# A change to a kernel

A Trainium2 kernel in raw Bass. Each change is traced through the code before it is run; then its result is given, and at the end why.

## The inputs

The reference program's inputs, by name, type and shape:

~~~text
x: float32 [8, 256, 128]
ctx_1024: float32 [8, 256, 128]
mask_BxSxS2_bf1: bool [8, 256, 256]
L0_attn_mem: float32 [64, 128]
L0_attn_wq: float32 [128, 128]
L0_attn_wk: float32 [128, 128]
L0_attn_wv: float32 [128, 128]
L0_attn_wo: float32 [128, 128]
L0_attn_w1: float32 [512, 128]
L0_attn_b1: float32 [512]
L0_attn_w2: float32 [128, 512]
L0_attn_b2: float32 [128]
L0_attn_lin1: float32 [128, 128]
L0_attn_lin2: float32 [128, 128]
L0_attn_alpha: float32 []
L0_attn_theta: float32 []
L0_xattn_wq: float32 [128, 128]
L0_xattn_bq: float32 [128]
L0_xattn_wk: float32 [128, 128]
L0_xattn_bk: float32 [128]
L0_xattn_wv: float32 [128, 128]
L0_xattn_bv: float32 [128]
L0_xattn_wo: float32 [128, 128]
L0_xattn_bo: float32 [128]
L0_ffn_router_w: float32 [8, 128]
L0_ffn_w1: float32 [8, 128, 512]
L0_ffn_w2: float32 [8, 512, 128]
L1_attn_W_Q: float32 [128, 128]
L1_attn_W_K: float32 [128, 128]
L1_attn_W_V: float32 [128, 128]
L1_xattn_igate_w: float32 [8, 384]
L1_xattn_igate_b: float32 [8]
L1_xattn_fgate_w: float32 [8, 384]
L1_xattn_fgate_b: float32 [8]
L1_xattn_out_w: float32 [128]
L1_ffn_gate_w: float32 [8, 128]
L1_ffn_gate_b: float32 [8]
L1_ffn_expert_w: float32 [8, 128, 128]
L1_ffn_expert_b: float32 [8, 128]
~~~

## The kernel

This version passes the check below. Parts that the changes do not touch are left out, as marked.

~~~python
from contextlib import ExitStack
import concourse.bass as bass
from concourse import mybir
F32 = mybir.dt.float32
BF16 = mybir.dt.bfloat16
U8 = mybir.dt.uint8
U32 = mybir.dt.uint32
ALU = mybir.AluOpType
ACT = mybir.ActivationFunctionType
AX = mybir.AxisListType
P = 128
B, S, D = 8, 256, 128
NB = 2
STEPS = B // NB
T = NB * S
NC = T // P
QC = S // P
M = 64
KW = M + S
HID = 512
FC = HID // P
# ... lines 22 to 25 left out
E = 8
# ... lines 27 to 39 left out
class Signal:
    def __init__(self, sem, per=1, primed=0, extra=0):
        self.sem, self.per, self.primed, self.extra = sem, per, primed, extra
    def count(self, step):
        return self.per + (self.extra if is_first(step) else 0)
    def at(self, step, n=None):
        n = self.count(step) if n is None else n
        return self.sem, self.before(step)[1] + n
    def before(self, step):
        return self.sem, step * self.per + self.primed + (0 if is_first(step) else self.extra)
    def prime(self, eng):
        eng.sem_inc(self.sem, self.primed)
def is_first(step):
    return isinstance(step, int) and step == 0
# ... lines 54 to 59 left out
    def link(self, ins, apart=None):
        self.n += 1
        ins.then_inc(self.links.sem, 1)
        if apart:
            wait_apart(self.eng, apart, *self.links.at(self.step, self.n))
        else:
            self.eng.wait_ge(*self.links.at(self.step, self.n))
# ... lines 67 to 74 left out
def decoder_kernel(nc, a, out, parts_dram):
    with ExitStack() as ctx:
        def sb(name, shape, dt=F32, scope=ctx):
            return scope.enter_context(nc.sbuf_tensor(name, shape, dt))
        def signal(name, per=1, primed=0, extra=0):
            return Signal(ctx.enter_context(nc.semaphore(name)), per, primed, extra)
        bank = [ctx.enter_context(nc.psum_tensor(f"bank{i}", [P, 512], F32)) for i in range(8)]
# ... lines 82 to 85 left out
        w1T_new = sb("w1T_new", [P, HID])
        w2T_new = sb("w2T_new", [P, FC, P])
        b1 = sb("b1", [P, FC])
# ... lines 89 to 93 left out
        moe_w1 = sb("moe_w1", [P, E, HID])
# ... lines 95 to 106 left out
        ident = sb("ident", [P, P])
# ... lines 108 to 116 left out
        row_sel = sb("row_sel", [96, P], BF16)
# ... lines 118 to 120 left out
        seen = sb("seen", [P, E])
# ... lines 122 to 125 left out
        hT = sb("hT", [P, FC, T + M])
        first_loaded = signal("first_loaded")
        load_w = signal("load_w")
# ... lines 129 to 131 left out
        masks_made = signal("masks_made", 11)
        sums_zero = signal("sums_zero")
        dve_pro = signal("dve_pro", 3)
# ... lines 135 to 144 left out
        k_copied_too = signal("k_copied_too", 2)
        NU = NB * QC
        MU_C = NB * H2
        scores_a = signal("scores_a", NU, extra=1)
        max_a = signal("max_a", NU, extra=1)
        exp_a = signal("exp_a", NU, extra=1)
        norm_a = signal("norm_a", NU, extra=1)
        pT_a = signal("pT_a", NU, extra=1)
        pTa_copied = signal("pTa_copied", NU, extra=1)
        pTb_copied = signal("pTb_copied", NU, extra=1)
        pv_a = signal("pv_a", NU, extra=1)
        oT_copied = signal("oT_copied", 1, extra=1)
# ... lines 157 to 175 stand in the diff
        SR = 2 * DH1 * len(TERMS)
        ones16 = sb("ones16", [NB * H2, S])
        neg_pm = sb("neg_pm", [96, 2, S], BF16)
        fb_parts = sb("fb_parts", [96, E * P], BF16)
        stacks = ExitStack()
        q_stack = sb("q_stack", [SR, H1 // 2, T], BF16, scope=stacks)
        k_stack = sb("k_stack", [SR, H1 // 2, 2, T], BF16, scope=stacks)
        v_aug = sb("v_aug", [P, NC, H1, 32], scope=stacks)
        neg_max = sb("neg_max", [96, 2, S], BF16, scope=stacks)
        x_in = sb("x_in", [P, NC, P], scope=stacks)
        xT_in = sb("xT_in", [P, T], scope=stacks)
        ctxT = sb("ctxT", [P, T], scope=stacks)
# ... lines 188 to 326 left out
        dve_c1 = counted_on(dve_a, 28)
# ... lines 328 to 331 left out
        scope_a = ExitStack()
        xin = sb("xin", [P, NB, KW], scope=scope_a)
        xtok = sb("xtok", [P, NC + 1, P], scope=scope_a)
        qT_mem = sb("qT_mem", [P, M], scope=scope_a)
        kpad = sb("kpad", [P, H0, NB, KW], scope=scope_a)
        stats = sb("stats", [P, 2, 16], scope=scope_a)
        oT = sb("oT", [P, T + M], scope=scope_a)
        vT_mem = sb("vT_mem", [P, M], scope=scope_a)
        eT = sb("eT", [P, T + M], scope=scope_a)
        etok = sb("etok", [P, NC + 1, P], scope=scope_a)
        w1T = sb("w1T", [P, HID], scope=scope_a)
        w2 = sb("w2", [P, HID], scope=scope_a)
        w2T = sb("w2T", [P, FC, P], scope=scope_a)
        no_rows = sb("no_rows", [P, SLOTS], scope=scope_a)
# ... lines 346 to 355 stand in the diff
        probs = sb("probs", [P, 2, H0, KB], scope=stage)
        probsT_a = sb("probsT_a", [P, 2, H0 * P], scope=stage)
        probsT_b = sb("probsT_b", [WIN, 2, H0 * P], scope=stage)
        stage.close()
        stage = ExitStack()
        th = sb("th", [P, 2, HID], scope=stage)
        ht = sb("ht", [P, 2, HID], scope=stage)
        sl = sb("sl", [P, 2, HID], scope=stage)
        dz = sb("dz", [P, 2, HID], scope=stage)
        stage.close()
        scope_a.close()
        scope_b = ExitStack()
        Xm = sb("Xm", [P, NC, P], scope=scope_b)
# ... lines 369 to 464 left out
        gi, gf, gl, cs, ga, pm, gm = (hT[0:NB * H2, k, half * S:(half + 1) * S] for k in range(FC) for half in range(2) if (k, half) != (FC - 1, 1))
# ... lines 466 to 481 left out
        def chunks(i):
            return NC + (1 if is_first(i) else 0)
# ... lines 484 to 493 left out
            return bank[6 + n % 2]
        pe_first = {5: 0, 7: 1, 8: 2, 9: 3, 12: 4, 14: 5}
        act_first = {3: 0, 6: 1, 7: 2, 8: 3, 10: 4, 12: 5, 15: 6}
        dve_first = {0: 0, 5: 1, 8: 2, 10: 3, 14: 4}
        def k_bank(n):
            return bank[6 + n % 2] if n < 20 else bank[4 + n % 4]
        first_w = [(w[n][:], a[n]) for n in square[:3]] + [
            (xin[:, 0, 0:M], a["L0_attn_memT"]),
            (xin[:, 1, 0:M], a["L0_attn_memT"]),
        ]
        loads_w = [(w[n][:], a[n]) for n in square[3:]] + [
            (w1T[:], a["L0_attn_w1T"]), (w2[:], a["L0_attn_w2"]),
# ... lines 506 to 512 stand in the diff
        ]
        late_w = [
            (router[:], a["L0_ffn_router_wT"]),
            (moe_w1[:], a["L0_ffn_w1"].rearrange("e d f -> d e f")),
            (moe_w2[:], a["L0_ffn_w2"].rearrange("e (k p) d -> p e k d", p=P)),
            (x_bq[:], a["L0_xattn_bq"].unsqueeze(1)), (x_bk[:], a["L0_xattn_bk"].unsqueeze(1)),
            (x_bv_rows[:], a["L0_xattn_bv"].partition_broadcast(P)),
            (x_bo_rows[:], a["L0_xattn_bo"].partition_broadcast(P)),
            (out_w_rows[:], a["L1_xattn_out_w"].partition_broadcast(P)),
            (ffn_gw[:], a["L1_ffn_gate_wT"]),
            (ffn_gb_rows[:], a["L1_ffn_gate_b"].partition_broadcast(P)),
            (ffn_w[:], a["L1_ffn_expert_wT"]),
            (ffn_b[:], a["L1_ffn_expert_b"].rearrange("e o -> (e o)").unsqueeze(0)),
        ]
        for row, gate_name in ((0, "igate"), (32, "fgate")):
            for b in range(NB):
                r = slice(row + H2 * b, row + H2 * (b + 1))
                late_w.append((gates_b[r, :], a[f"L1_xattn_{gate_name}_b"].unsqueeze(1)))
                late_w.append((gates_w[:, b, :, r], a[f"L1_xattn_{gate_name}_wT"].rearrange("(j p) e -> p j e", p=P)))
        late_loaded = signal("late_loaded")
# ... lines 533 to 535 left out
        def _(sp):
            for dst, src in first_w:
                sp.dma_start(dst, src).then_inc(first_loaded.sem, 16)
            def load_xin(i):
                sp.dma_start(xin[:, :, M:KW], a["xT"][:, bass.ds(i * T, T)].rearrange("d (b t) -> d b t", b=NB)).then_inc(xin_loaded.sem, 16)
# ... lines 541 to 543 left out
            for dst, src in loads_w:
                sp.dma_start(dst, src).then_inc(load_w.sem, 16)
# ... lines 546 to 574 left out
            def stack_k(i):
                sp.wait_ge(*k_saved.at(i))
                for s in range(2):
                    for r, (_, part) in enumerate(TERMS):
                        lo = (2 * r + s) * DH1
                        sp.dma_start(k_stack[lo:lo + DH1, :, s, :], of_heads(0, part)[DH1 * s:DH1 * (s + 1)]).then_inc(k_stacked.sem, 16)
            def stack_q(i):
                for j in range(3):
                    sp.wait_ge(*q_saved[j].at(i))
                    for r in [r for r, term in enumerate(TERMS) if term[0] == j]:
                        sp.dma_start(q_stack[2 * DH1 * r:2 * DH1 * (r + 1)], of_heads(1, j)).then_inc(q_stacked.sem, 16)
# ... lines 586 to 618 left out
            def load_kpad2(i):
                for h in range(H2):
                    r = slice(DH2 * h, DH2 * h + DH2)
# ... lines 622 to 651 left out
        def _(pool):
# ... lines 653 to 658 left out
            pool.memset(ident[:], 0.0)
            pool.memset(window[:], 0.0)
            made.link(pool.memset(mem_mask[:], 0.0))
            select(made, ident[:], ALU.not_equal, 1.0, 0, [[-1, P]], 1)
            select(made, mem_mask[:], ALU.is_ge, NEG, 0, [[-1, M]], 1)
            select(made, window[:], ALU.is_gt, NEG, 0, [[1, KB]], -1)
            select(made, window[:], ALU.is_ge, NEG, WIN, [[-1, KB]], 1)
            made.close()
            pool.memset(ones[:], 1.0).then_inc(const_ready.sem, 1)
            pool.memset(future_b[:], 0.0)
            pool.memset(past_b[:], 0.0)
            pool.memset(before_b[:], 1.0)
            pool.memset(head_sel[:], 0.0)
            pool.memset(row_sel[:], 0.0)
            pool.memset(eps[:], EPS)
# ... lines 674 to 680 stand in the diff
            made.link(pool.memset(ones_b[:], 1.0))
            pool.memset(v_aug[:, :, :, DH1:DH1 + 1], 1.0)
            select(made, future_b[:], ALU.is_ge, NEG, 0, [[-1, P]], 1)
            select(made, past_b[:], ALU.is_ge, NEG, 0, [[1, P]], -1)
            select(made, before_b[:], ALU.is_gt, 0.0, 0, [[1, P]], -1)
            for part in range(3):
                rows = slice(32 * part, 32 * part + H1)
                select(made, head_sel[rows], ALU.not_equal, 1.0, 0, [[-1, H1], [0, P]], 1)
                select(made, row_sel[32 * part:32 * part + 1], ALU.not_equal, 1.0, 0, [[0, P]], 1)
            made.link(pool.tensor_copy(ident_b[:], ident[:]))
            made.close()
            def residual(i):
                pool.wait_ge(*x_norm_h.at(i))
                pool.tensor_tensor(x_res[:], X1, x_bo_rows[:].unsqueeze(1).to_broadcast([P, NC, P]), ALU.add).then_inc(x_plus.sem, 1)
            def split_k(i):
                pool.wait_ge(*kh_ready.at(i))
                pool_chain = Chain(pool, pool_b, i)
                pool_chain.link(pool.tensor_tensor(kr[:], kf[:], k_parts[:, 0, :], ALU.subtract), passed)
                pool_chain.link(pool.tensor_copy(k_parts[:, 1, :], kr[:]))
                pool.tensor_tensor(k_parts[:, 2, :], kr[:], k_parts[:, 1, :], ALU.subtract).then_inc(k_parts_ready.sem, 1)
# ... lines 701 to 759 left out
        def _(pe):
            pe.wait_ge(first_loaded.sem, 16 * len(first_w))
            pe.matmul(bank[1][:, 0:M], w["L0_attn_wqT"][:], xin[:, 0, 0:M], start=True, stop=True)
            pe.matmul(bank[1][:, M:2 * M], w["L0_attn_wkT"][:], xin[:, 0, 0:M], start=True, stop=True).then_inc(mem_qk.sem, 1)
# ... lines 764 to 766 left out
            def swa_and_gradients(i):
                nu, last_c = chunks(i), chunks(i) - 1
                pe.wait_ge(*xin_loaded.at(i))
                pe.matmul(bank[5][:], w["L0_attn_wqT"][:], xin[:, :, M:KW], start=True, stop=True)
                pe.matmul(bank[6][:], w["L0_attn_wkT"][:], xin[:, :, M:KW], start=True, stop=True).then_inc(qk_ready.sem, 1)
                for b in range(NB):
                    for j, (k0, n) in enumerate([(0, P), (P, P), (2 * P, M)]):
                        last = pe.matmul(v_banks[b][0:n, j * P:(j + 1) * P], xin[:, b, k0:k0 + n],
# ... lines 775 to 792 left out
                def transposes(u):
# ... lines 794 to 798 left out
                        pe.wait_ge(*pTb_copied.at(i, u))
                    wait_apart(pe, passed, *norm_a.at(i, u + 1))
                    s = u % 2
                    for h in range(H0):
                        if c is None:
                            last = pe.transpose(bank[3][0:M, h * P:h * P + M], probs[0:M, s, h, 0:M], ident[0:M, 0:M])
                        else:
                            pe.transpose(bank[3][:, h * P:(h + 1) * P], probs[:, s, h, 0:P], ident[:])
                            last = pe.transpose(bank[4][0:WIN, h * P:(h + 1) * P], probs[:, s, h, P:KB], ident[:])
                    last.then_inc(pT_a.sem, 1)
                def outputs(u):
                    b, c = units[u]
                    s = u % 2
# ... lines 812 to 818 stand in the diff
                            last = pe.matmul(bank[1][r, 0:M], vtok[0:M, 0, 0, r], probsT_a[0:M, s, h * P:h * P + M], start=True, stop=True)
                    else:
                        cols = slice((b * QC + c) * P, (b * QC + c + 1) * P)
                        for h, r in heads:
                            pe.matmul(bank[7][r, cols], vtok[:, b, c, r], probsT_a[:, s, h * P:(h + 1) * P], start=True, stop=False)
                        for h, r in heads:
                            last = pe.matmul(bank[7][r, cols], vtok[0:WIN, b, c + 1, r], probsT_b[:, s, h * P:(h + 1) * P], start=False, stop=True)
                    last.then_inc(pv_a.sem, 1)
                scores(0)
                if not is_first(i):
                    pe.wait_ge(*grads_added.before(i))
                scores(1)
                for u in range(nu):
# ... lines 832 to 835 left out
                    if u == 0:
                        pe.wait_ge(load_w.sem, 16 * len(loads_w))
                    elif u < FC:
                        pe.wait_ge(*z_copied.at(i, u))
                    if u < FC:
                        pe.matmul(bank[1][:], w1T[:, u * P:(u + 1) * P], xin[:, :, M:KW], start=True, stop=True).then_inc(zT_a.sem, 1)
# ... lines 842 to 844 left out
                if is_first(i):
                    pe.matmul(bank[2][:, 0:M], w["L0_attn_woT"][:], oT[:, T:T + M], start=True, stop=True).then_inc(swa_ready.sem, 1)
                    for k in range(FC):
                        last = pe.matmul(bank[1][:, M * (k + 1):M * (k + 2)], w1T[:, k * P:(k + 1) * P], xin[:, 0, 0:M], start=True, stop=True)
                    last.then_inc(zT_a.sem, 1)
                pe.wait_ge(*hT_a.at(i))
                for k in range(FC):
                    last = pe.matmul(bank[3][:], w2T[:, k, :], hT[:, k, 0:T], start=(k == 0), stop=(k == FC - 1))
                if is_first(i):
                    for k in range(FC):
                        last = pe.matmul(bank[4][:, 0:M], w2T[:, k, :], hT[:, k, T:T + M], start=(k == 0), stop=(k == FC - 1))
                last.then_inc(pred_a.sem, 1)
                pe.wait_ge(*e_ready.at(i))
                for c in range(NC):
                    last = pe.transpose(bank[7][:, c * P:(c + 1) * P], eT[:, c * P:(c + 1) * P], ident[:])
                if is_first(i):
                    last = pe.transpose(bank[1][0:M, 0:P], eT[:, T:T + M], ident[:])
                last.then_inc(eT_tr.sem, 1)
                pe.wait_ge(*vT_copied.at(i))
                pe.wait_ge(*etok_copied.at(i))
                def z_and_dh(c):
                    n = P if c < NC else M
                    zb, db = zd_banks(c)
                    if c >= 3:
# ... lines 869 to 879 stand in the diff
                for c in range(last_c + 1):
                    n, s = (P if c < NC else M), c % 2
                    pe.wait_ge(*dz_ready.at(i, c + 1))
                    pe.matmul(bank[0][:], xtok[0:n, c, :], dz[0:n, s], start=(c == 0), stop=(c == last_c))
                    for k in range(FC):
                        pe.matmul(bank[1][:, k:k + 1], dz[0:n, s, k * P:(k + 1) * P], ones[0:n, 0:1],
                                  start=(c == 0 and k == 0), stop=(c == last_c), skip_group_check=True)
                    pe.matmul(bank[1][:, FC:FC + 1], etok[0:n, c, :], ones[0:n, 0:1], start=False, stop=(c == last_c), skip_group_check=True)
                    pe.matmul(bank[3][:], etok[0:n, c, :], ht[0:n, s], start=(c == 0), stop=(c == last_c)).then_inc(grads_ready.sem, 1)
                    if c + 3 <= last_c:
                        z_and_dh(c + 3)
            swa_and_gradients(0)
# ... lines 892 to 894 left out
            for k in range(FC):
                last = pe.transpose(bank[4][:, k * P:(k + 1) * P], grad2[:, k * P:(k + 1) * P], ident[:])
            last.then_inc(upd_pe.sem, 1)
            def head(i, n):
# ... lines 899 to 908 left out
                if n == 5:
                    pe.wait_ge(*g_ready.at(i, 1))
                    for k in range(FC):
                        last = pe.matmul(bank[1][:], w2T_new[:, k, :], hT[:, k, 0:T], start=(k == 0), stop=(k == FC - 1))
# ... lines 913 to 916 left out
                if n == 7:
                    pe.wait_ge(*merged.at(i))
                    for c in range(NC):
                        last = pe.transpose(bank[1][:, c * P:(c + 1) * P], g1[:, c * P:(c + 1) * P], ident[:])
                    last.then_inc(merged_tr.sem, 1)
                if n == 8:
                    for c in range(NC):
                        pe.wait_ge(*x_norm_h.at(i, c + 1))
                        last = pe.transpose(bank[1][:, c * P:(c + 1) * P], X1[:, c, :], ident[:])
# ... lines 926 to 938 left out
            def mix(i, following):
# ... lines 940 to 943 left out
                def scores_q(n):
# ... lines 945 to 947 left out
                    for c in range(QC):
                        last = pe.matmul(q_bank(n)[:, c * S:(c + 1) * S],
                                         q_stack[:, h // 2, b * S + c * P:b * S + (c + 1) * P],
                                         k_stack[:, h // 2, h % 2, b * S:(b + 1) * S], start=True, stop=True)
                    last.then_inc(s_ready.sem, 1)
                def maxima_T(m):
# ... lines 954 to 956 left out
                    for c in range(QC):
                        last = pe.transpose(bank[3][0:8, c * P:(c + 1) * P], mx[:, c, 8 * (m % 2):8 * (m % 2) + 8], ident[:])
                    last.then_inc(mx_tr.sem, 1)
                def scores_k(n):
# ... lines 961 to 971 left out
                    for c in range(QC):
                        dst = k_bank(n)[:, c * S:(c + 1) * S]
                        pe.matmul(dst, k_stack[:, h // 2, h % 2, b * S + c * P:b * S + (c + 1) * P],
                                  q_stack[:, h // 2, b * S:(b + 1) * S], start=True, stop=False)
                        pe.matmul(dst, ident_b[:], add_k[:, b * QC + c, :], start=False, stop=False)
                        last = pe.matmul(dst, head_sel[:, h % 8, :], neg_max[:, (n // 8) % 2, :], start=False, stop=True)
                    last.then_inc(sT_ready.sem, 1)
                def values(b, g):
# ... lines 980 to 982 left out
                    for c in range(QC):
                        for j in range(4):
                            last = pe.matmul(bank[0][32 * j:32 * j + 32, (g % 2) * S:(g % 2 + 1) * S],
                                             v_aug[:, b * QC + c, 4 * g + j, :], pT[:, g % 2, j, c, :],
                                             start=(c == 0), stop=(c == QC - 1))
                    last.then_inc(pv_ready.sem, 1)
                def outputs_T(b):
# ... lines 990 to 992 left out
                    for g in range(G):
                        for c in range(QC):
                            last = pe.transpose(bank[2 + c][:, g * P:(g + 1) * P], o_heads[:, g, c * P:(c + 1) * P], ident[:])
# ... lines 996 to 1025 left out
                for c in range(NC):
                    last = pe.transpose(bank[0][:, c * P:(c + 1) * P], o_tok_m[:, c, :], ident[:])
# ... lines 1028 to 1034 left out
                for b in range(NB):
                    for c in range(QC):
                        pe.wait_ge(*x_norm_m.at(i, b * QC + c + 1))
                        last = pe.transpose(bank[7 - b][:, c * P:(c + 1) * P], Xm[:, b * QC + c, :], ident[:])
# ... lines 1039 to 1052 left out
            def experts():
                def to_columns(e):
                    pe.wait_ge(*rows_loaded[e % 2].at(e // 2))
                    for half in range(2):
                        if e > 0:
                            pe.wait_ge(*rowsT_ready.at(e - 1, half + 1))
                        for t in range(TILES // 2):
                            last = pe.transpose(bank[half][:, t * ROWS:(t + 1) * ROWS], rows[0:ROWS, e % 2, half * (TILES // 2) + t, :], ident[0:ROWS, 0:ROWS])
# ... lines 1061 to 1092 left out
            def first(i, n):
                par = i % 2
                if n == 0:
# ... lines 1096 to 1098 left out
                    for c in range(NC):
                        pe.wait_ge(*norm_1.at(i, c + 1))
                        last = pe.transpose(bank[0][:, c * P:(c + 1) * P], X[:, par, c, :], ident[:])
# ... lines 1102 to 1124 left out
                if n == 4:
                    for b in range(NB):
                        pe.wait_ge(*aexp_ready.at(i, b + 1))
                        for j in range(3):
                            last = pe.transpose(bank[b][:, j * P:(j + 1) * P], ap[:, b, j, :], ident[:])
# ... lines 1130 to 1141 left out
                if n == 6:
                    for c in range(NC):
                        pe.wait_ge(*norm_1.at(i, NC + c + 1))
                        last = pe.transpose(bank[0][:, c * P:(c + 1) * P], X[:, par, c, :], ident[:])
# ... lines 1146 to 1149 left out
                if n == 8:
                    wait_apart(pe, passed, *pm_ready.at(i))
                    for c in range(QC):
                        pe.transpose(bank[0][:, c * GR:(c + 1) * GR], ga[:, c * P:(c + 1) * P], ident[0:GR, 0:GR])
                    for c in range(QC):
                        last = pe.transpose(bank[0][:, (QC + c) * GR:(QC + c + 1) * GR], gm[:, c * P:(c + 1) * P], ident[0:GR, 0:GR])
# ... lines 1156 to 1162 left out
            def second(i, following):
                par = i % 2
                def decays(n):
                    if n >= 2:
                        pe.wait_ge(*decay_made.at(i, n - 1))
                    pe.matmul(e_bank(n)[:, 0:S], head_sel[:, n, :], neg_pm[:, par, :], start=True, stop=True).then_inc(eu_ready.sem, 1)
# ... lines 1169 to 1185 left out
                def back_to_tokens(b):
                    pe.wait_ge(*o5_copied.at(i, b + 1))
                    for c in range(QC):
                        for g in range(2):
                            last = pe.transpose(bank[2 + b][:, (c * 2 + g) * P:(c * 2 + g + 1) * P], o5[:, b, g, c * P:(c + 1) * P], ident[:])
# ... lines 1191 to 1212 left out
                for b in range(NB):
                    for c in range(QC):
                        pe.wait_ge(*norm_4.at(i, b * QC + c + 1))
                        last = pe.transpose(bank[2 + b][:, c * P:(c + 1) * P], X[:, par, b * QC + c, :], ident[:])
# ... lines 1217 to 1222 left out
                for n, (c, half) in enumerate(f_units):
# ... lines 1224 to 1233 left out
                    pe.matmul(bank[4 + n % 4][:], row_sel[:], fb_parts[:, half * 512:(half + 1) * 512], start=False, stop=True).then_inc(f_ready.sem, 1)
# ... lines 1235 to 1251 left out
        def _(act):
            act.wait_ge(*mem_qk.at(0))
            act.copy(qT_mem[:], bank[1][:, 0:M]).then_inc(mem_q_done.sem, 1)
            def swa_and_gradients(i):
# ... lines 1256 to 1258 left out
                for h in range(2, H0):
                    r = slice(DH0 * h, DH0 * h + DH0)
# ... lines 1261 to 1265 left out
                def exponentials(u):
                    n, keys, s = (M, M, u % 2) if units[u][1] is None else (P, KB, u % 2)
                    act.wait_ge(*max_a.at(i, u + 1))
                    for h in range(H0):
                        last = act.activation(probs[0:n, s, h, 0:keys], probs[0:n, s, h, 0:keys], ACT.Exp,
                                              bias=stats[0:n, s, 4 + h:5 + h], scale=float(DH0) ** -0.5,
                                              accum_out=stats[0:n, s, 8 + h:9 + h])
                    last.then_inc(exp_a.sem, 1)
                exponentials(0)
                exponentials(1)
                for u, (b, c) in enumerate(units[:nu]):
                    s = u % 2
                    act.wait_ge(*pT_a.at(i, u + 1))
                    if c is None:
                        act.copy(probsT_a[0:M, s].rearrange("p (h q) -> p h q", h=H0)[:, :, 0:M],
                                 bank[3][0:M].rearrange("p (h q) -> p h q", h=H0)[:, :, 0:M]).then_inc(pTa_copied.sem, 1)
                    else:
                        act.copy(probsT_a[:, s], bank[3][:]).then_inc(pTa_copied.sem, 1)
                    if u + 2 < nu:
# ... lines 1285 to 1302 stand in the diff
                act.wait_ge(*eT_tr.at(i))
                act.copy(etok[:, 0:NC, :], bank[7][:].rearrange("p (c d) -> p c d", c=NC)).then_inc(etok_copied.sem, 1)
                if is_first(i):
                    act.copy(etok[0:M, NC, :], bank[1][0:M, 0:P]).then_inc(etok_copied.sem, 1)
                for c in range(chunks(i)):
                    n, s = (P if c < NC else M), c % 2
                    act.wait_ge(*zd_ready.at(i, c + 1))
                    if c >= 2:
                        act.wait_ge(*dz_ready.at(i, c - 1))
                        act.wait_ge(*grads_ready.at(i, c - 1))
                    act.activation(th[0:n, s], zd_banks(c)[0][0:n], ACT.Tanh, scale=0.5)
                    act.activation(ht[0:n, s], zd_banks(c)[0][0:n], ACT.Silu).then_inc(sg_ready.sem, 1)
            swa_and_gradients(0)
            with act.Fori(0, STEPS - 1) as i:
                swa_and_gradients(i + 1)
            def head(i, n):
                if n < FC:
                    act.wait_ge(*zT_b.at(i, n + 1))
                    act.activation(hT[:, n, 0:T], bank[1][:], ACT.Silu, bias=b1_new[:, n:n + 1]).then_inc(hT_b.sem, 1)
# ... lines 1322 to 1328 left out
                if n == 7:
                    act.preload_act_table_set(LOG_EXP)
                    act.wait_ge(*var_h.at(i))
                    act.activation(log_var_h[:], mv_h[:, :, 1], ACT.Ln, bias=eps[:, 0:1]).then_inc(rstd_h.sem, 1)
# ... lines 1333 to 1337 left out
            def keys(i):
                act.wait_ge(*k_b.at(i))
                act.activation(kf[:], bank[1][:], ACT.Identity, bias=x_bk[:, 0:1]).then_inc(kf_ready.sem, 1)
                act.wait_ge(*kf_ready.at(i))
                act.copy(k_parts[:, 0, :], kf[:]).then_inc(kh_ready.sem, 1)
            def roots(mean_var, log, root, var, done, at):
                for b in range(NB):
                    cc = slice(b * QC, (b + 1) * QC)
                    act.wait_ge(*at(var, b + 1))
                    act.activation(log[:, cc], mean_var[:, cc, 1], ACT.Ln, bias=eps[:, 0:1]).then_inc(done.sem, 1)
# ... lines 1348 to 1381 left out
            def experts():
                for e in range(E):
                    for n in range(2 * FC):
# ... lines 1385 to 1388 left out
                        act.activation(he[:, e % 2, k, half * HALF:(half + 1) * HALF], bank[4 + n % 4][:, 0:HALF], ACT.Silu).then_inc(he_ready.sem, 1)
            def root(mean_var, log, out, var, done, i, half=0):
                act.wait_ge(*var.at(i, var.per * (half + 1) // (done.per // 2)))
                act.activation(log[:], mean_var[:, :, 1], ACT.Ln, bias=eps[:, 0:1]).then_inc(done.sem, 1)
                act.wait_ge(*done.at(i, 2 * half + 1))
                act.activation(out[:], log[:], ACT.Exp, scale=-0.5).then_inc(done.sem, 1)
            def first(i, n):
# ... lines 1396 to 1407 left out
                if n == 4:
                    scale = float(D) ** -0.5
                    for b in range(NB):
                        act.wait_ge(*amax_ready.at(i, b + 1))
                        act.activation(ap[:, b, 0, :], bank[b][:, 0:P], ACT.Exp, bias=ast[:, 1, 2 * b:2 * b + 1], scale=scale,
                                       accum_out=ast[:, 2, 2 * b:2 * b + 1])
                        act.activation(ap[:, b, 1:3, :], bank[b][:, P:3 * P].rearrange("p (j k) -> p j k", j=2), ACT.Exp,
                                       bias=ast[:, 1, 2 * b + 1:2 * b + 2], scale=scale,
# ... lines 1416 to 1425 left out
                if n == 8:
# ... lines 1427 to 1429 left out
                    act.activation(gl[:], cs[:], ACT.Ln, bias=1.0).then_inc(ln_ready.sem, 1)
                if n == 9:
                    act.wait_ge(*cols_ready.at(i))
                    act.copy(a_col[:, par].rearrange("p (b c) h -> p c b h", b=NB), cols[:, 0]).then_inc(a_col_ready.sem, 1)
            cols = bank[0][:, 0:2 * NC * H2].rearrange("p (n c b h) -> p n c b h", n=2, c=QC, b=NB)
            def second(i, following):
# ... lines 1436 to 1441 left out
                act.activation(em_col[:, par].rearrange("p (b c) h -> p c b h", b=NB), cols[:, 1], ACT.Exp, scale=-1.0).then_inc(em_col_ready.sem, 1)
                act.wait_ge(*a_col_ready.at(i))
                for n in range(MU):
# ... lines 1445 to 1448 left out
                    act.activation(decay[:, n % DEEP, 0:S], e_bank(n)[:, 0:S], ACT.Exp, bias=a_col[:, par, b * QC, h:h + 1])
                    act.activation(decay[:, n % DEEP, S:S + P], e_bank(n)[:, P:S], ACT.Exp, bias=a_col[:, par, b * QC + 1, h:h + 1]).then_inc(decay_made.sem, 1)
# ... lines 1451 to 1460 left out
                act.activation(hm[:, 1, :], hm[:, 0, :], ACT.Ln, bias=eps[:, 0:1], scale=1.0 / DH2).then_inc(rstd2_ready.sem, 1)
# ... lines 1462 to 1497 left out
        def _(dve):
# ... lines 1499 to 1503 left out
            for h in range(H0):
                r = slice(DH0 * h, DH0 * h + DH0)
# ... lines 1506 to 1509 left out
            def swa_and_gradients(i):
                nu = chunks(i)
                chain = Chain(dve, dve_a, i)
                dve.wait_ge(*qk_ready.at(i))
                for h in range(2):
                    r = slice(DH0 * h, DH0 * h + DH0)
# ... lines 1516 to 1529 left out
                def normalise(u):
# ... lines 1531 to 1533 left out
                    dve.tensor_tensor(probs[0:n, s, :, 0:keys], probs[0:n, s, :, 0:keys],
                                      stats[0:n, s, 12:16].unsqueeze(2).to_broadcast([n, H0, keys]), ALU.mult).then_inc(norm_a.sem, 1)
# ... lines 1536 to 1542 left out
                        dve.memset(probsT_b[:, s, 0:1], 0.0).then_inc(pTb_copied.sem, 1)
                    else:
                        dve.tensor_copy(probsT_b[:, s], bank[4][0:WIN]).then_inc(pTb_copied.sem, 1)
                    if u + 2 < nu:
                        maxima(u + 2)
                    if u + 1 < nu:
                        normalise(u + 1)
                dve.wait_ge(*swa_ready.at(i, 1))
                dve.tensor_copy(vT_all[:, bass.ds(i * T, T)], bank[0][:]).then_inc(vT_copied.sem, 1)
                dve.wait_ge(*vT_copied.at(i))
                dve.wait_ge(*pred_a.at(i))
                last = dve.scalar_tensor_tensor(eT[:, 0:T], bank[3][:], b2[:, 0:1], vT_all[:, bass.ds(i * T, T)], ALU.add, ALU.subtract)
                if is_first(i):
# ... lines 1556 to 1569 stand in the diff
                    if c >= 2:
                        dve.wait_ge(*grads_ready.at(i, c - 1))
                    chain.link(dve.scalar_tensor_tensor(sl[0:n, s], ht[0:n, s], -1.0, th[0:n, s], ALU.add, ALU.mult))
                    chain.link(dve.tensor_tensor(sl[0:n, s], ht[0:n, s], sl[0:n, s], ALU.subtract))
                    dve.scalar_tensor_tensor(dz[0:n, s], sl[0:n, s], 1.0, zd_banks(c)[1][0:n], ALU.add, ALU.mult).then_inc(dz_ready.sem, 1)
                dve.wait_ge(*grads_ready.at(i))
                dve.tensor_tensor(grad_b[:], grad_b[:], bank[1][:, 0:FC + 1], ALU.add)
                dve.tensor_tensor(grad1[:], grad1[:], bank[0][:], ALU.add)
                dve.tensor_tensor(grad2[:], grad2[:], bank[3][:], ALU.add).then_inc(grads_added.sem, 1)
                chain.close()
            swa_and_gradients(0)
            dve.tensor_scalar(rate[:, 2:3], rate[:, 0:1], -1.0, 1.0, ALU.mult, ALU.add)
            dve.tensor_scalar(rate[:, 3:4], rate[:, 1:2], -1.0, None, ALU.mult)
            dve.tensor_scalar(rate[:, 4:5], rate[:, 1:2], -0.5, None, ALU.mult).then_inc(upd_dve.sem, 1)
            dve.wait_ge(upd_dve.sem, 1)
            pairs = [(w1T_new[:], w1T[:], grad1[:], 4), (b1_new[:], b1[:], grad_b[:, 0:FC], 4), (b2_new[:], b2[:], grad_b[:, FC:FC + 1], 3),
                     (w2T_new[:].rearrange("p k d -> p (k d)"), w2T[:].rearrange("p k d -> p (k d)"), bank[4][:], 3)]
            for new, old, grad, step_of in pairs:
                last = dve.tensor_scalar(new, old, rate[:, 2:3], None, ALU.mult)
            last.then_inc(upd_dve.sem, 1)
            with dve.Fori(0, STEPS - 1) as i:
                swa_and_gradients(i + 1)
            dve.wait_ge(upd_dve.sem, 2)
            dve.wait_ge(*grads_added.before(STEPS))
            for n, (new, old, grad, step_of) in enumerate(pairs):
                if n == len(pairs) - 1:
                    dve.wait_ge(*upd_pe.at(0))
# ... lines 1597 to 1602 stand in the diff
            pro.link(dve.tensor_copy(fb_m[:], fb_row[:, 0]))
            dve.tensor_copy(fb_parts[32:33, :], fb_m[:])
            dve.tensor_tensor(fb_parts[64:65, :], fb_row[:, 0], fb_m[:], ALU.subtract).then_inc(fb_ready.sem, 1)
            def statistics(chain, x, st, m, ready, parts=NB, done=None):
                part = [range(p * NC // parts, (p + 1) * NC // parts) for p in range(parts)]
                marks = []
                for p in range(parts):
                    if done:
                        dve.wait_ge(*done[p])
                    for c in part[p]:
                        last = dve.bn_stats(st[:, c, :], x[:, c, :])
                    marks.append(chain.mark(last))
                for p in range(parts):
# ... lines 1616 to 1619 left out
            def head(i, n, chain):
# ... lines 1621 to 1635 left out
                if n == 8:
                    dve.wait_ge(*rstd_h.at(i))
                    for c in range(NC):
                        dve.tensor_scalar(X1[:, c, :], R1[:, c, :], mv_h[:, c, 0:1], recip_h[:, c:c + 1], ALU.subtract, ALU.mult).then_inc(x_norm_h.sem, 1)
                if n == 9:
# ... lines 1641 to 1644 left out
                    chain.link(dve.tensor_tensor(qr[:], qf[:], q_parts[:, 0, :], ALU.subtract))
                    dve.tensor_copy(q_parts[:, 1, :], qr[:]).then_inc(q_parts_ready.sem, 1)
                    dve.wait_ge(*q_parts_ready.at(i, 2))
                    dve.tensor_tensor(q_parts[:, 2, :], qr[:], q_parts[:, 1, :], ALU.subtract).then_inc(q_parts_ready.sem, 1)
                    chain.close()
            def values(i):
                dve.wait_ge(*v_b.at(i))
                dve.tensor_tensor(v_aug[:, :, :, 0:DH1], bank[5][:].rearrange("p (c h d) -> p c h d", c=NC, h=H1),
                                  x_bv_rows[:].rearrange("p (h d) -> p h d", h=H1).unsqueeze(1).to_broadcast([P, NC, H1, DH1]), ALU.add).then_inc(v_aug_ready.sem, 1)
            later = {13: 4, 16: 5, 20: 6, 25: 7, 29: 8}
            def mix(i, following):
# ... lines 1656 to 1658 left out
                def negated(m):
# ... lines 1660 to 1662 left out
                    mt, dst = bank[3][0:8, 0:S], neg_max[:, m % 2]
                    chain.link(dve.tensor_scalar(dst[0:8], mt, -1.0, None, ALU.mult))
                    chain.link(dve.scalar_tensor_tensor(neg_r[:], mt, -1.0, dst[0:8], ALU.mult, ALU.subtract))
                    chain.link(dve.tensor_copy(neg_m[:], neg_r[:]))
                    dve.tensor_copy(dst[32:40], neg_m[:])
                    dve.tensor_tensor(dst[64:72], neg_r[:], neg_m[:], ALU.subtract).then_inc(neg_max_ready.sem, 1)
# ... lines 1669 to 1683 left out
                for b in range(NB):
# ... lines 1685 to 1689 left out
                    for c in range(QC):
                        last = dve.tensor_tensor(o_tok_m[:, b * QC + c, :].rearrange("p (h d) -> p h d", h=H1), heads[c][:, :, 0:DH1],
                                                 rec[:, c, :].unsqueeze(2).to_broadcast([P, H1, DH1]), ALU.mult)
# ... lines 1693 to 1698 left out
                for b in range(NB):
                    cc = slice(b * QC, (b + 1) * QC)
# ... lines 1701 to 1705 left out
                for b in range(NB):
                    dve.wait_ge(*rstd_m.at(i, 2 * (b + 1)))
                    for c in range(b * QC, (b + 1) * QC):
                        dve.tensor_scalar(Xm[:, c, :], Rm[:, c, :], mv_m[:, c, 0:1], recip_m[:, c:c + 1], ALU.subtract, ALU.mult).then_inc(x_norm_m.sem, 1)
# ... lines 1710 to 1716 left out
                dve.tensor_tensor(share[:, 0, :], top[:, :, 1], top[:, :, 0], ALU.subtract).then_inc(share_diff.sem, 1)
                dve.wait_ge(*share_diff.at(i))
                chain.link(dve.tensor_copy(top_f[:], top_i[:, :, 0:2]))
                for j in range(2):
                    last = dve.tensor_tensor(pick[:, j], iota_e[:].unsqueeze(1).to_broadcast([P, NC, E]),
# ... lines 1722 to 1725 left out
                chain.link(dve.tensor_tensor(rank[:], bank[0][:, P:P + NC * E].rearrange("p (c e) -> p c e", c=NC),
                                             seen[:].unsqueeze(1).to_broadcast([P, NC, E]), ALU.add))
                dve.tensor_tensor(seen[:], bank[0][:, P + NC * E:P + (NC + 1) * E], seen[:], ALU.add)
                dve.tensor_scalar(fits[:], rank[:], float(CAP), None, ALU.is_lt)
                chain.link(dve.scalar_tensor_tensor(place[:], rank[:], float(CAP - 1), first_slot[:].unsqueeze(1).to_broadcast([P, NC, E]), ALU.min, ALU.add))
# ... lines 1731 to 1737 left out
                chain.link(dve.tensor_tensor(slot_f[:], spot, trash[:], ALU.subtract))
# ... lines 1739 to 1747 left out
            def experts():
# ... lines 1749 to 1754 left out
                def rows_of(e):
                    for part in range(2):
# ... lines 1757 to 1759 left out
                        t = slice(part * (TILES // 2), (part + 1) * (TILES // 2))
# ... lines 1761 to 1768 left out
            def first(i, n, chain):
# ... lines 1770 to 1789 left out
                if n == 1:
                    dve.wait_ge(*rstd_1.at(i, 2))
                    for c in range(NC):
                        dve.tensor_scalar(X[:, par, c, :], mix_sum[:, c, :], mv[:, c, 0:1], rstd[:, c:c + 1], ALU.subtract, ALU.mult).then_inc(norm_1.sem, 1)
# ... lines 1794 to 1814 left out
                if n == 5:
                    dve.wait_ge(*rstd_1.at(i))
                    for c in range(NC):
                        dve.tensor_scalar(X[:, par, c, :], mix_sum[:, c, :], mv[:, c, 0:1], rstd[:, c:c + 1], ALU.subtract, ALU.mult).then_inc(norm_1.sem, 1)
# ... lines 1819 to 1823 left out
                if n == 7:
                    dve.wait_ge(*ln_ready.at(i))
                    chain.link(dve.scalar_tensor_tensor(gf[:], gf[:], 0.0, gl[:], ALU.min, ALU.subtract))
                    chain.link(dve.tensor_tensor_scan(cs[:], ones16[:], gf[:], 0.0, ALU.mult, ALU.add))
                    chain.link(dve.tensor_tensor(ga[:], gi[:], cs[:], ALU.subtract))
                    chain.link(dve.tensor_tensor_scan(pm[:], ones16[:], ga[:], NEG, ALU.mult, ALU.max))
                    dve.tensor_tensor(gm[:], cs[:], pm[:], ALU.add).then_inc(pm_ready.sem, 1)
                if n == 8:
                    parts = neg_pm[:, par, :]
                    chain.link(dve.tensor_scalar(parts[0:GR], pm[:], -1.0, None, ALU.mult))
                    chain.link(dve.scalar_tensor_tensor(gi[:], pm[:], -1.0, parts[0:GR], ALU.mult, ALU.subtract))
                    chain.link(dve.tensor_copy(pb2[:], gi[:]))
                    dve.tensor_copy(parts[32:32 + GR], pb2[:])
                    dve.tensor_tensor(parts[64:64 + GR], gi[:], pb2[:], ALU.subtract).then_inc(neg_pm_ready.sem, 1)
                    chain.close()
            def output(i):
# ... lines 1840 to 1842 left out
                for c in range(NC):
                    dve.tensor_scalar(Y[:, c, :], R[:, c, :], mv_2[:, c, 0:1], rstd_2[:, c:c + 1], ALU.subtract, ALU.mult).then_inc(norm_5.sem, 1)
            def second(i, following):
# ... lines 1846 to 1850 left out
                def normaliser(b, part):
                    src = bank[2 + b][:].rearrange("p (c h j) -> p c h j", c=QC, h=H2)
                    cc = slice(b * QC, (b + 1) * QC)
                    ch = slice(b * QC * H2, (b + 1) * QC * H2)
# ... lines 1855 to 1862 left out
                    if part == 1:
                        chain.link(dve.tensor_scalar(den[:, cc], den[:, cc], 1e-6, None, ALU.add))
                        chain.link(dve.reciprocal(den[:, cc], den[:, cc]))
                        chain.link(dve.tensor_tensor(hh[:, cc], src[:, :, :, 0:DH2], den[:, cc].unsqueeze(3).to_broadcast([P, QC, H2, DH2]), ALU.mult))
                    if part == 2:
                        chain.link(dve.tensor_reduce(hm[:, 0, ch], h3[:, ch], AX.X, ALU.add))
                        chain.link(dve.tensor_scalar(hm[:, 1, ch], hm[:, 0, ch], 1.0 / DH2, None, ALU.mult))
                        chain.link(dve.tensor_tensor(h3[:, ch], h3[:, ch], hm[:, 1, ch].unsqueeze(2).to_broadcast(wide), ALU.subtract))
# ... lines 1871 to 1897 left out
                chain.link(dve.tensor_tensor(h3, h3, hrs[:].unsqueeze(2).to_broadcast(wide), ALU.mult))
                hx = hh.rearrange("p c h d -> p c (h d)")
                chain.link(dve.tensor_tensor(hx, hx, out_w_rows[:].unsqueeze(1).to_broadcast([P, NC, P]), ALU.mult))
                done = []
                for b in range(NB):
                    cc = slice(b * QC, (b + 1) * QC)
                    done.append(dve_c2.at(i, chain.mark(dve.tensor_tensor(R[:, cc], hx[:, cc], X[:, par, cc], ALU.add))))
                statistics(chain, R, bn_2, mv_2, var_4, done=done)
                for b in range(NB):
                    dve.wait_ge(*rstd_4.at(i, 2 * (b + 1)))
                    for c in range(b * QC, (b + 1) * QC):
                        dve.tensor_scalar(X[:, par, c, :], R[:, c, :], mv_2[:, c, 0:1], rstd_2[:, c:c + 1], ALU.subtract, ALU.mult).then_inc(norm_4.sem, 1)
# ... lines 1910 to 1912 left out
                chain.link(dve.tensor_tensor(fl[:], bank[3][:, S:S + NB * E].rearrange("p (b e) -> p b e", b=NB),
                                             ffn_gb_rows[:].unsqueeze(1).to_broadcast([P, NB, E]), ALU.add), passed)
# ... lines 1915 to 1918 left out
                chain.link(dve.tensor_tensor(hm[:, 0, 0:NB * E].rearrange("p (b e) -> p b e", b=NB), fl[:], ftop[:, :, 0:1].to_broadcast([P, NB, E]), ALU.subtract))
# ... lines 1920 to 1926 left out
                chain.link(dve.tensor_tensor(fgate[:], fgate[:], fs[:, 1, :].unsqueeze(2).to_broadcast([P, NB, E]), ALU.mult))
# ... lines 1928 to 1963 left out
_PLAIN = ["x", "ctx_1024", "mask_BxSxS2_bf1", "L0_attn_mem", "L0_attn_w2", "L0_attn_b1", "L0_attn_b2",
# ... lines 1965 to 1967 left out
def kernel(**inputs):
# ... lines 1969 to 1979 left out
    laid["L0_attn_b1_cols"] = _np.transpose(_np.reshape(inputs["L0_attn_b1"], (FC, P)))
# ... lines 1981 to 1993 left out
~~~

## The check

Each version is built for the chip and then run in the instruction-level simulator with its race detector on. The run must end, and the outputs must be finite and agree with the reference within bounds. A version can fail by a data race, a semaphore race, a deadlock, NaN or inf, wrong values, a read of memory that it has not written, or a refusal by the build. The simulator fills memory that was never written with NaN and refuses most reads of bytes that still belong to an earlier tile.

## Change 1, to the kernel above

~~~diff
--- before.py
+++ after.py
@@ -157,19 +157,18 @@
         swa_ready = signal("swa_ready", 1, extra=1)
         vT_copied = signal("vT_copied", 1, extra=1)
         zT_a = signal("zT_a", FC, extra=1)
-        z_copied = signal("z_copied", FC)
+        z_copied = signal("z_copied", FC, extra=1)
         hT_a = signal("hT_a", FC, extra=FC)
         pred_a = signal("pred_a", 1)
         e_ready = signal("e_ready", 1)
         eT_tr = signal("eT_tr", 1)
         etok_copied = signal("etok_copied", 1, extra=1)
         zd_ready = signal("zd_ready", NC, extra=1)
-        b1_split = signal("b1_split")
         sg_ready = signal("sg_ready", NC, extra=1)
         dz_ready = signal("dz_ready", NC, extra=1)
         grads_ready = signal("grads_ready", NC, extra=1)
         grads_added = signal("grads_added", 1)
-        dve_a = signal("dve_a", 2 * NU + 2 * NC, extra=2 + 1 + 2 + 3)
+        dve_a = signal("dve_a", 2 * NU + 2 * NC, extra=2 + 1 + 2)
         upd_pe = signal("upd_pe")
         upd_dve = signal("upd_dve")
         updated = signal("updated")
@@ -346,10 +345,7 @@
         grad1 = sb("grad1", [P, HID], scope=scope_a)
         grad2 = sb("grad2", [P, HID], scope=scope_a)
         grad_b = sb("grad_b", [P, FC + 1], scope=scope_a)
-        b1_row = sb("b1_row", [1, HID], scope=scope_a)
-        b1_rest = sb("b1_rest", [1, HID], scope=scope_a)
-        b1_mid = sb("b1_mid", [1, HID], BF16, scope=scope_a)
-        b1_parts = sb("b1_parts", [96, HID], BF16, scope=scope_a)
+        zs = sb("zs", [P, FC, T + M], scope=scope_a)
         stage = ExitStack()
         qT = sb("qT", [P, T], scope=stage)
         vtok = sb("vtok", [P, NB, 3, P], scope=stage)
@@ -506,7 +502,6 @@
             (w2T[:], a["L0_attn_w2T"].rearrange("(k p) d -> p k d", p=P)),
             (b1[:], a["L0_attn_b1_cols"]),
             (b2[:], a["L0_attn_b2"].unsqueeze(1)),
-            (b1_row[:], a["L0_attn_b1"].unsqueeze(0)),
             (rate[:, 0:1], a["L0_attn_alpha"].partition_broadcast(P)),
             (rate[:, 1:2], a["L0_attn_theta"].partition_broadcast(P)),
             (xtok[0:M, NC, :], a["L0_attn_mem"]),
@@ -674,7 +669,7 @@
             pool.iota(iota_e[:], pattern=[[1, E]], base=0, channel_multiplier=0, allow_small_or_imprecise_dtypes=True)
             pool.iota(first_slot[:], pattern=[[SLOTS, E]], base=0, channel_multiplier=0, allow_small_or_imprecise_dtypes=True)
             pool.iota(trash[:], pattern=[[P, PAIRS]], base=E * SLOTS, channel_multiplier=1, allow_small_or_imprecise_dtypes=True)
-            for t in (b1_parts, q_stack, k_stack, neg_max, neg_pm, v_aug, seen, fb_parts):
+            for t in (q_stack, k_stack, neg_max, neg_pm, v_aug, seen, fb_parts):
                 pool.memset(t[:], 0.0)
             pool.memset(ones16[:], 1.0)
             made = Chain(pool, masks_made, 0)
@@ -812,7 +807,7 @@
                     pe.wait_ge(*pTb_copied.at(i, u + 1))
                     wait_apart(pe, passed, *pTa_copied.at(i, u + 1))
                     if c is None:
-                        pe.wait_ge(*z_copied.at(i))
+                        pe.wait_ge(*z_copied.at(i, FC))
                     heads = [(h, slice(DH0 * h, DH0 * h + DH0)) for h in range(H0)]
                     if c is None:
                         for h, r in heads:
@@ -869,11 +864,12 @@
                         pe.wait_ge(*dz_ready.at(i, c - 2))
                     if c >= 2:
                         pe.wait_ge(*sg_ready.at(i, c - 1))
-                    x_c = xin[:, c // QC, M + (c % QC) * P:M + (c % QC + 1) * P] if c < NC else xin[:, 0, 0:M]
-                    pe.matmul(zb[0:n], x_c, w1T[:], start=True, stop=False)
-                    pe.matmul(zb[0:n], row_sel[:, 0:n], b1_parts[:], start=False, stop=True)
+                    cols = slice(c * P, c * P + n)
+                    for k in range(FC):
+                        pe.transpose(zb[0:n, k * P:(k + 1) * P], zs[:, k, cols], ident[:])
                     pe.matmul(db[0:n], eT[:, c * P:c * P + n], w2[:], start=True, stop=True).then_inc(zd_ready.sem, 1)
-                pe.wait_ge(*b1_split.at(0))
+                if is_first(i):
+                    pe.wait_ge(*z_copied.at(i))
                 for c in range(3):
                     z_and_dh(c)
                 pe.wait_ge(*xtok_loaded.at(i))
@@ -1285,18 +1281,22 @@
                         exponentials(u + 2)
                     if u < FC:
                         act.wait_ge(*zT_a.at(i, u + 1))
-                        act.activation(hT[:, u, 0:T], bank[1][:], ACT.Identity, bias=b1[:, u:u + 1]).then_inc(z_copied.sem, 1)
+                        act.activation(zs[:, u, 0:T], bank[1][:], ACT.Identity, bias=b1[:, u:u + 1]).then_inc(z_copied.sem, 1)
                 act.wait_ge(*pv_a.at(i))
                 act.copy(oT[:, 0:T], bank[7][:]).then_inc(oT_copied.sem, 1)
                 if is_first(i):
                     act.copy(oT[:, T:T + M], bank[1][:, 0:M]).then_inc(oT_copied.sem, 1)
-                act.wait_ge(*z_copied.at(i))
+                act.wait_ge(*z_copied.at(i, FC))
                 for k in range(FC):
-                    act.activation(hT[:, k, 0:T], hT[:, k, 0:T], ACT.Silu).then_inc(hT_a.sem, 1)
+                    act.activation(hT[:, k, 0:T], zs[:, k, 0:T], ACT.Silu).then_inc(hT_a.sem, 1)
                 if is_first(i):
                     act.wait_ge(*zT_a.at(i))
-                for k in range(FC if is_first(i) else 0):
-                    act.activation(hT[:, k, T:T + M], bank[1][:, M * (k + 1):M * (k + 2)], ACT.Silu, bias=b1[:, k:k + 1]).then_inc(hT_a.sem, 1)
+                    for k in range(FC):
+                        last = act.activation(zs[:, k, T:T + M], bank[1][:, M * (k + 1):M * (k + 2)], ACT.Identity, bias=b1[:, k:k + 1])
+                    last.then_inc(z_copied.sem, 1)
+                    act.wait_ge(*z_copied.at(i))
+                    for k in range(FC):
+                        act.activation(hT[:, k, T:T + M], zs[:, k, T:T + M], ACT.Silu).then_inc(hT_a.sem, 1)
                 if is_first(i):
                     act.wait_ge(*swa_ready.at(i))
                     act.copy(vT_mem[:], bank[2][:, 0:M]).then_inc(vT_copied.sem, 1)
@@ -1556,14 +1556,6 @@
                     chain.link(dve.scalar_tensor_tensor(eT[:, T:T + M], bank[4][:, 0:M], b2[:, 0:1], vT_mem[:], ALU.add, ALU.subtract))
                     last = dve.tensor_scalar(eT[:, T:T + M], eT[:, T:T + M], float(B), None, ALU.mult)
                 last.then_inc(e_ready.sem, 1)
-                if is_first(i):
-                    dve.wait_ge(load_w.sem, 16 * len(loads_w))
-                    dve.wait_ge(*masks_made.at(0))
-                    chain.link(dve.tensor_copy(b1_parts[0:1, :], b1_row[:]))
-                    chain.link(dve.tensor_tensor(b1_rest[:], b1_row[:], b1_parts[0:1, :], ALU.subtract))
-                    chain.link(dve.tensor_copy(b1_mid[:], b1_rest[:]))
-                    dve.tensor_copy(b1_parts[32:33, :], b1_mid[:])
-                    dve.tensor_tensor(b1_parts[64:65, :], b1_rest[:], b1_mid[:], ALU.subtract).then_inc(b1_split.sem, 1)
                 for c in range(chunks(i)):
                     n, s = (P if c < NC else M), c % 2
                     dve.wait_ge(*sg_ready.at(i, c + 1))
@@ -1597,6 +1589,7 @@
                 last = dve.scalar_tensor_tensor(new, grad, rate[:, step_of:step_of + 1], new, ALU.mult, ALU.add)
             last.then_inc(updated.sem, 1)
             dve.wait_ge(late_loaded.sem, 16 * len(late_w))
+            dve.wait_ge(*masks_made.at(0))
             pro = Chain(dve, dve_pro, 0)
             pro.link(dve.tensor_copy(fb_parts[0:1, :], ffn_b[:]))
             pro.link(dve.tensor_tensor(fb_row[:, 0], ffn_b[:], fb_parts[0:1, :], ALU.subtract))
~~~

### Trace

1. The diff, hunk by hunk.
- Signals: `z_copied` gains `extra=1`; `b1_split` goes; `dve_a` extra falls from 8 to 5.
- SBUF: `b1_row`, `b1_rest`, `b1_mid`, `b1_parts` go; `zs` [P, FC, T+M] F32 arrives in `scope_a`.
- `loads_w` loses the `b1_row` load.
- Pool: `b1_parts` leaves the memset list.
- PE `outputs`: the `c is None` wait becomes `z_copied.at(i, FC)`.
- PE `z_and_dh`: two matmuls into `zb` become FC transposes of `zs`; the `b1_split` wait becomes `z_copied.at(i)` on the first step.
- ACT: z goes to `zs`, Silu reads `zs` and writes `hT`; the memory columns go through `zs` as well.
- DVE: the b1 split block goes; a `masks_made` wait is added before `pro`.

2. `z_copied` values. per=4, extra=1. Step 0: `before` = 0, count 5, `at(0)` = 5, `at(0, FC)` = 4. Step 1: before = 4+0+1 = 5, `at(1,4)` = 9, `at(1)` = 9. Step 3: before = 13, at = 17. Increments: step 0 gives four from the u loop (u<4) and one from the memory block, 5; later steps give 4. They agree. `z_copied.at(i, u)` for u = 1..3 in PE waits for u copies, unaffected apart from the base. For symbolic i, `before` adds extra 1; `is_first` is false for a loop register, so the base stands.

3. Number of units. `chunks(0)` = NC+1 = 5, with NC = 512/128 = 4; later 4. In step 0 the u loop has u = 0..4, z copies for u<4. The `c is None` unit is u = 4, and `outputs(4)` waits `z_copied` ≥ 4. Could it be met before the ACT copies are issued? ACT in iteration u=3 waits `pT_a` 4 and `zT_a` 4, both earlier PE work than the outputs of unit 4. With the old at(i) = 4 the value is identical. Had the wait become 5 it would have deadlocked, since the fifth increment needs the fifth `zT_a`, issued after `swa_ready`. It was changed to FC, so no cycle.

4. ACT memory block. `act.wait_ge(*zT_a.at(i))` waits 5, met when PE issues the four w1T matmuls into bank[1] columns M..5M = 64..320 and increments. These matmuls have no printed wait besides those left out above; they are unchanged. ACT copies `oT[:, T:T+M]` from bank[1][:, 0:M] beforehand, unchanged. Then ACT writes `zs[:, k, T:T+M]` four times, the last increments `z_copied` to 5. ACT is strict FIFO, so the last completion follows the earlier ones; the same pattern of `last.then_inc` serves throughout. `act.wait_ge(*z_copied.at(i))` = 5 orders the Silu reads. Four `hT_a` increments: count per=4, extra=4, total 8. Agrees.

5. Does the Silu of `zs[:, k, 0:T]` wait? `z_copied.at(i, FC)` covers all four copies. PE `hT_a.at(i)` follows.

6. PE reads of `zs`. For c<4, cols c*128..c*128+128 inside 0:512, written by ACT before `z_copied` 4. In step 0 PE waits 5. In later steps no explicit wait stands in `z_and_dh`; is PE ordered with the copies? PE waits `hT_a.at(i)` before pred matmuls; ACT's Silu of step i comes after its own wait on all of `z_copied` of step i. So hT_a's increments follow the copies causally. In addition `hT_a` comes after a wait, which makes the ordering transitive through semaphores. That closes.
In step 0 c=4: n=64, cols = slice(512, 576), inside T+M = 576.

7. WAR on `zs`: step i+1's ACT writes `zs[:, 0, 0:T]` at u=0 after `pT_a.at(i+1, 1)` and `zT_a.at(i+1, 1)`. These come from PE after all of PE's transposes of step i were issued. Did they complete? `zd_ready` increments on the db matmul after them and MATMULs complete in program order; ACT itself waited `zd_ready.at(i, c+1)` for every c in step i. ACT therefore has a direct edge from every transpose. ACT's own Silu reads of `zs` in step i precede writes in i+1; PE waited `hT_a`, and ACT waited later PE work, so that is ordered. Closed.

8. Transpose legality. `pe.transpose(zb[0:n, k*P:(k+1)*P], zs[:, k, cols], ident[:])`: input [128, n], identity 128×128, output [n, 128]. The form agrees with `eT[:, T:T+M]` → `bank[1][0:M, 0:P]`. All F32, output in fp32 PSUM. Four outputs fill 512 columns of one bank. Each transpose carries a clear of the bank's bits but not data, and nothing accumulates, which the Trainium skill's PSUM page describes as fine for four transposes in a bank. Then `db` is another bank, start and stop both True.

9. Accuracy. Former z was x·w1T plus a three-part bf16 bias in fp32; now fp32 z plus fp32 bias, transposed by identity. `hT` used the same values before. The PE transpose of fp32 passes through the array; `eT` uses the same path. No loss beyond bounds is visible.

10. Does `zb` WAR hold? z_and_dh's waits for c>=3 and c>=2 stay; the first three use banks that the old matmul wrote with the same preconditions. The old `b1_split.at(0)` wait also ordered PE after DVE's `e_ready` and split in step 0. Was it a hidden guard on a bank? DVE reads bank[3] and bank[4] for eT before `e_ready`, which PE awaits. ACT's reads: bank[7] and bank[1] for etok, guarded by `etok_copied`; bank[2] for vT_mem, guarded by `vT_copied`; DVE's read of bank[0] by vT_copied too. In later steps b1_split was already met, so it guarded only step 0. Banks 5 and 6 (qk) were read by the score path much earlier. Closed.

11. DVE `dve_a`. Removed three chain links, extra 8 → 5: 2+1+2. `dve_c1 = counted_on(dve_a, 28)` uses a literal. NU = 4, so per = 2*4+2*4 = 16; total over STEPS = 4: 64 + extra. Old: 72; new: 69. What is 28 here? `counted_on` is left out. If it built a base from `dve_a`'s total it presumably takes per-step arguments, and 28 may be the count per step of the later chain; the base would follow from the signal. If it used an end literal, neither 72 nor 69 appears as 28. So the literal is not the base of dve_a's total.

12. The remaining links in step 0. The chunk loop: two links per chunk, 5 chunks = 10 = 2*NC + 2. The eT memory link = 1. Units: 2 per unit, 5 units = 10 = 2*NU + 2. Total 16 + 5 = 21, matching.

13. Removed waits on DVE: `load_w` and `masks_made`. What on DVE rested on them? `fb_parts` is memset by pool and written in `pro`; the new `masks_made` wait covers it. masks_made per = 11: links after the memsets, the last at the end; masks_made at 11 orders every memset before, as the same pool queue's links wait. `seen`, `neg_max`, `neg_pm`, `v_aug` come after that wait.
`load_w`: the update reads `rate[:, 0:1]`, `w1T`, `b1`, `w2T` after swa(0), and `b2[:, 0:1]` reads eT. DVE awaits `pred_a`, which PE raises after its own `load_w` wait at u=0, so transitively loaded. ACT reads `b1` after `zT_a`, behind the same PE wait. `first_loaded`/`loads_w` counts use `len`.

14. Pool side: who else relied on b1_parts' memset or on row_sel? `row_sel` stays for the f matmul, on PE, and the b1_split wait had given PE a view of `masks_made`. Later uses of row_sel, `head_sel` and `ident_b` on PE: `mix` uses `ident_b`, `head_sel`; PE awaits `neg_max` from DVE, which has waited masks_made in `pro`. row_sel's f units come later still. PE's ident needs an earlier wait in left-out lines, or `const_ready`; unaffected.
Pool-written q_stack zeros against SP's `stack_k` DMAs: SP waits `k_saved`, which depends on `k_parts_ready`, raised by Pool in `split_k` after the memsets. `split_k` on pool itself follows in order. `values` on DVE writes v_aug after `pro`. Closed.

15. Space. `zs`: 4*576*4 = 9216 bytes. Removed: 2048+2048+1024+1024 = 6144. Growth is 3072 bytes per partition. The total of `scope_a` cannot be formed with lines left out. `scope_a` peak includes probs stage; scope_b shares with it. A shift of 3 KiB in `scope_a` is modest. The scope_a tiles overlap scope_b's Xm and others; uses of scope_b before scope_a ends? Addresses shift by 3072 after `grad_b`, for qT, vtok, probs, th..dz. Late loads into scope_b tiles could overlap `zs`: `zs` is last read by PE in step 3's z_and_dh, ordered before `grads_ready`, `grads_added`, `updated`. ACT's last read precedes that. Writers of scope_b come after `updated` or PE work. Closed as far as printed.

16. Weighing. Counts agree, each moved wait has a covering edge, operands are legal. The riskiest new access is PE's read of `zs` in later steps without its own z wait, closed by `pe.wait_ge(*hT_a.at(i))`. Residual risk is the SBUF total and `counted_on`. The forecast is a pass.

Verdict before the run: it passes the check (chance of passing: 80 in 100).

### Result

The version passed the check. It also gave the right result on a Trainium2 chip.

## Why change 1 passed

A near version failed with a data race:

~~~text
RaceCondition: Single-core race (core 0)
WRITE(fb_parts) without proper synchronization with prior op WRITE(fb_parts) which is Pool instruction #31, but this WRITE is only synchronized with Pool instructions through #15.
Prior Instruction I-377 :  PL Memset out=[dt.bfloat16@fb_parts_set:[[1024, 96], [1, 1024]]] mode=Const constant=0 
Current Instruction I-5446 : DVE TensorCopy wait:S[late_loaded]>=320 out=[dt.bfloat16@fb_parts_set:[[1024, 1], [1, 1024]]] in=[dt.float32@ffn_b_set:[[1024, 1], [1, 1024]]]  update:S[dve_pro]++1
~~~

From that version to this one:

~~~diff
--- before.py
+++ after.py
@@ -1590,4 +1590,5 @@
             last.then_inc(updated.sem, 1)
             dve.wait_ge(late_loaded.sem, 16 * len(late_w))
+            dve.wait_ge(*masks_made.at(0))
             pro = Chain(dve, dve_pro, 0)
             pro.link(dve.tensor_copy(fb_parts[0:1, :], ffn_b[:]))
~~~

The place where the change could most easily have broken is the removed `if is_first(i):` block on DVE. It held `dve.wait_ge(*masks_made.at(0))`, a wait made for `b1_parts`. That wait also ordered every later DVE write after Pool's memsets, among them `fb_parts` in the loop `for t in (q_stack, k_stack, neg_max, neg_pm, v_aug, seen, fb_parts)`. In the kernel before the change it protected `fb_parts` too.

This version puts `dve.wait_ge(*masks_made.at(0))` before `pro`. `masks_made` reaches 11 from one `ones_b` link, three selects, six selects in the part loop and one `ident_b` copy. All follow the memsets in Pool's order, so the wait covers `fb_parts`.

The near version lacks only that line. Its message names DVE I-5446, the copy into `fb_parts[0:1, :]`, against Pool's memset I-377, which is Pool instruction #31. DVE was synchronized with Pool only through #15. The wait on `late_loaded` there, 320 for 20 loads, orders the DMA loads and not Pool's memset. The rule, from the message, is that a write must be synchronized with an earlier write of the same bytes by another engine.

The new `zs` path is closed by `z_copied`, `hT_a` and `zd_ready`.

The trace in hindsight. Step 13 decided it: it listed the waits lost with the removed block and found the new `masks_made` wait covering `fb_parts`, the pair in the near version's message. Step 16 ranked PE's read of `zs` as the riskiest access, while the run that failed shows the `fb_parts` order was.

Step 14 is false in "Pool-written q_stack zeros against SP's `stack_k` DMAs": `stack_k` writes `k_stack`, and `stack_q` writes `q_stack`. Step 13 is false in "`b2[:, 0:1]` reads eT": the `scalar_tensor_tensor` reads `b2[:, 0:1]` and writes `eT`. The order that it draws from `pred_a` still holds.

The other numbers recount, such as 21 links and 3072 bytes of growth. Step 11 on `counted_on`, the banks of `zd_banks` in steps 8 and 10, the two links per unit in step 12, the `k_saved` order in step 14 and the scope sharing in step 15 rest on left-out lines or a guess. The pass settles the space and `counted_on` doubts for the build and the simulator.

To carry over. When a change removes a block that held a semaphore wait, list the later accesses on that engine that relied on the wait for another buffer, here `fb_parts` behind `masks_made`, and check that a wait still stands before the first of them.
